# A change to a kernel

A Trainium2 kernel in Tile for eight cores. Each change is traced through the code before it is run; then its result is given, and at the end why.

## The inputs

From the reference program:

~~~python
kernel_name = 'mk_rec_standalone_d1_rec_r8_d2cd60'
_drawn_inputs = setup_float32
def setup_float32(seed: int=0):
    np.random.seed(seed)
    _w = jnp.asarray
    def _rec_inputs():
        import jax
        import jax.numpy as jnp
        _rk = jax.random.key(0)
        r_inputs = -7.10856e-05 + 0.999911 * jax.random.normal(jax.random.fold_in(_rk, 1), (2048, 128, 128), jnp.float32)
        return r_inputs
    r_inputs = _rec_inputs()
    def _L0_rec_setup():
        import jax, jax.numpy as jnp
        import numpy as np
        BS, F, E = (512, 128, 128)
        A, NH = (128, 2)
        key = jax.random.key(0)
        ks = jax.random.split(key, 12)
        s = 0.02
        return {'inputs': jax.random.normal(ks[0], (BS, F, E), dtype=jnp.float32), 'unary_w': jax.random.normal(ks[1], (NH, E), dtype=jnp.float32) * s, 'unary_b': jax.random.normal(ks[2], (NH,), dtype=jnp.float32) * s, 'wq_w': jax.random.normal(ks[3], (A, E), dtype=jnp.float32) * s, 'wq_b': jax.random.normal(ks[4], (A,), dtype=jnp.float32) * s, 'wk_w': jax.random.normal(ks[5], (A, E), dtype=jnp.float32) * s, 'wk_b': jax.random.normal(ks[6], (A,), dtype=jnp.float32) * s, 'wv_w': jax.random.normal(ks[7], (A, E), dtype=jnp.float32) * s, 'wv_b': jax.random.normal(ks[8], (A,), dtype=jnp.float32) * s, 'res_w': jax.random.normal(ks[9], (E, E), dtype=jnp.float32) * s, 'res_b': jax.random.normal(ks[10], (E,), dtype=jnp.float32) * s}
    _L0_rec_all = _L0_rec_setup()
    _L0_rec_in = {k: v for k, v in _L0_rec_all.items() if k in ('unary_w', 'unary_b', 'wq_w', 'wq_b', 'wk_w', 'wk_b', 'wv_w', 'wv_b', 'res_w', 'res_b')}
    del _L0_rec_all
    return {'r_inputs': r_inputs, 'L0_rec_unary_w': _L0_rec_in['unary_w'], 'L0_rec_unary_b': _L0_rec_in['unary_b'], 'L0_rec_wq_w': _L0_rec_in['wq_w'], 'L0_rec_wq_b': _L0_rec_in['wq_b'], 'L0_rec_wk_w': _L0_rec_in['wk_w'], 'L0_rec_wk_b': _L0_rec_in['wk_b'], 'L0_rec_wv_w': _L0_rec_in['wv_w'], 'L0_rec_wv_b': _L0_rec_in['wv_b'], 'L0_rec_res_w': _L0_rec_in['res_w'], 'L0_rec_res_b': _L0_rec_in['res_b']}
def setup_float32(seed=0):
    import zlib
    import numpy as np
    out = dict(_drawn_inputs(seed))
    spreads = {}
    factors = {'L0_rec_unary_b': 200.0,
     'L0_rec_wq_w': 8.0,
     'L0_rec_wq_b': 8.0,
     'L0_rec_wk_w': 8.0,
     'L0_rec_wk_b': 8.0}
    for name, (base, spread) in spreads.items():
        noise = np.random.default_rng([zlib.crc32(name.encode()), seed]).standard_normal(out[name].shape)
        drawn = base * np.exp(spread * noise) if base else spread * noise
        out[name] = jnp.asarray(drawn.astype(out[name].dtype))
    for name, factor in factors.items():
        out[name] = (out[name] * factor).astype(out[name].dtype)
    return out
def setup_inputs():
    return {k: jnp.asarray(v).astype(jnp.bfloat16) for k, v in setup_float32(0).items()}
~~~

## The kernel

This version passes the check below.

~~~python
from concourse import bass, mybir
from concourse.libnrt import logical_to_physical_core_id, PhysicalAddress
from concourse.kernels.custom_comms.operand import get_peer_info
BF = mybir.dt.bfloat16
F32 = mybir.dt.float32
AF = mybir.ActivationFunctionType
ALU = mybir.AluOpType
AX = mybir.AxisListType
NB = 6
CH = 1024
LEAD = 2
NG = 34
NG4 = 33
NG0 = 256 - 3 * NG - 4 * NG4
NGR = (NG0, NG, NG, NG, NG4, NG4, NG4, NG4)
CHUNKS = (NG // 2, NG - 2, NG)
FX = 8
LO, HI = 1e-25, 1e25
XB = 16
def input_shard_spec():
    return {}
def _pa(arm, rank):
    base = arm.logical - arm.logical % 8
    return PhysicalAddress.from_phys(
        logical_to_physical_core_id(base + rank, arm.node_id_4, trn_type="TRN2"), node_id=arm.node_id_4)
def kernel(tc, ins, outs):
    nc = tc.nc
    PE, DV, AC, PO = nc.tensor, nc.vector, nc.scalar, nc.gpsimd
    out = outs[0]
    x = ins["r_inputs"]
    outv = out[:, :, :].rearrange("(g h) f e -> g (h f e)", h=8)
    xg = x[:, :, :].rearrange("(g h) f e -> g (h f e)", h=8)
    pid = nc.sync.partition_id()
    is0 = (pid == 0)
    not0 = (pid > 0)
    far = (pid > 3)
    near = not0 * (pid < 4)
    base = nc.s_assert_within(not0 * (pid * NG - (NG - NG0)) - far * ((pid - 4) * (NG - NG4)), 0, 256 - NG,
                              skip_runtime_bounds_check_because="pid is in range(8)")
    from contextlib import ExitStack
    with ExitStack() as es:
        P1 = es.enter_context(tc.sbuf_pool(name="const", bufs=1))
        TP = es.enter_context(tc.sbuf_pool(name="tp", bufs=6))
        WP = es.enter_context(tc.sbuf_pool(name="wp", bufs=2))
        FP = es.enter_context(tc.sbuf_pool(name="fp", bufs=1))
        MP = es.enter_context(tc.sbuf_pool(name="mp", bufs=3))
        SP = es.enter_context(tc.sbuf_pool(name="sp", bufs=4))
        PQ = es.enter_context(tc.psum_pool(name="pq", bufs=2))
        PS = es.enter_context(tc.psum_pool(name="pst", bufs=2))
        PV = es.enter_context(tc.psum_pool(name="pv", bufs=1))
        PM = es.enter_context(tc.psum_pool(name="pm", bufs=2))
        xt_in = {}
        xring = [P1.tile([128, 4, 256], BF, name=f"x{k}") for k in range(XB)]
        def load_x(g):
            t = xt_in[g] = xring[g % XB]
            src = xg[bass.ds(base + g, 1)].flatten().rearrange("(c p f) -> p c f", p=128, f=256)
            if g == 0:
                for k in range(2):
                    nc.sync.dma_start(out=t[:, 2 * k:2 * k + 2], in_=src[:, 2 * k:2 * k + 2])
            else:
                nc.sync.dma_start(out=t[:], in_=src, **({} if g < NG0 else {"cond": not0 if g < NG4 else near}))
        es.enter_context(tc.manual_schedule(engines={mybir.EngineType.PE, mybir.EngineType.DVE, mybir.EngineType.Activation,
                                                     mybir.EngineType.SP, mybir.EngineType.Pool}))
        load_x(0)
        wraw = P1.tile([128, 4, 128], BF, name="wraw")
        bq2 = P1.tile([2, 2, 64], BF, name="bq2")
        bk2 = P1.tile([2, 2, 64], BF, name="bk2")
        bv2 = P1.tile([2, 64], BF, name="bv2")
        rb2 = P1.tile([2, 64], BF, name="rb2")
        uw = P1.tile([2, 128], BF, name="uw")
        wnames = ("L0_rec_wq_w", "L0_rec_wk_w", "L0_rec_wv_w", "L0_rec_res_w")
        for i in range(4):
            nc.scalar.dma_start(out=wraw[:, i, :], in_=ins[wnames[i]][:, :])
        zero = P1.tile([128, 512], BF, name="zero")
        DV.memset(zero[:], 0.0)
        warm = P1.tile([1, 1], F32, name="warm")
        DV.memset(warm[:], 0.0)
        AC.activation(warm[:], warm[:], AF.Exp)
        for g in range(1, XB):
            load_x(g)
        idb = P1.tile([128, 128], BF, name="idb")
        PO.memset(idb[:], 0.0)
        PO.affine_select(out=idb[:], in_=idb[:], compare_op=ALU.not_equal, fill=1.0, base=0,
                         pattern=[[-1, 128]], channel_multiplier=1)
        for t, n in ((bq2, "L0_rec_wq_b"), (bk2, "L0_rec_wk_b")):
            PO.dma_start(out=t[:], in_=ins[n][:].rearrange("(j o d) -> j o d", j=2, o=1).to_broadcast([2, 2, 64]))
        idf = P1.tile([128, 128], F32, name="idf")
        PO.memset(idf[:], 0.0)
        PO.affine_select(out=idf[:], in_=idf[:], compare_op=ALU.not_equal, fill=1.0, base=0,
                         pattern=[[-1, 128]], channel_multiplier=1)
        PO.dma_start(out=uw[:], in_=ins["L0_rec_unary_w"][:, :])
        for t, n in ((bv2, "L0_rec_wv_b"), (rb2, "L0_rec_res_b")):
            PO.dma_start(out=t[:], in_=ins[n][:].rearrange("(j d) -> j d", j=2))
        hm = P1.tile([128, 4], BF, name="hm")
        DV.memset(hm[:], 0.0)
        for c in range(4):
            DV.memset(hm[32 * c:32 * c + 32, c:c + 1], 1.0 / 64)
        jsum = P1.tile([2, 4, 32], BF, name="jsum")
        DV.memset(jsum[:], 64.0)
        DV.memset(jsum[:, :, 24:32], 0.0)
        rsel = P1.tile([2, 4, 32], BF, name="rsel")
        DV.memset(rsel[:], 0.0)
        wu = P1.tile([128, 8, 32], BF, name="wu")
        DV.memset(wu[:], 0.0)
        c2 = P1.tile([2, 2], BF, name="c2")
        DV.tensor_scalar(out=c2[:], in0=idf[0:2, 0:2], scalar1=-0.5, scalar2=None, op0=ALU.add)
        lsel = P1.tile([2, 128], BF, name="lsel")
        DV.tensor_copy(lsel[:].rearrange("p (l m) -> p l m", l=2), idf[0:2, 0:2].unsqueeze(2).to_broadcast([2, 2, 64]))
        DV.tensor_scalar(out=rsel[:, :, 24:26], in0=idf[0:2, 0:2].unsqueeze(1).to_broadcast([2, 4, 2]), scalar1=128.0,
                         scalar2=None, op0=ALU.mult)
        mpj = P1.tile([128, 4, 2], F32, name="mpj")
        DV.tensor_reduce(out=mpj[:], in_=idf[:].rearrange("p (a k j) -> p a j k", a=4, j=2), axis=AX.X, op=ALU.add)
        m16 = P1.tile([128, 16], F32, name="m16")
        DV.tensor_reduce(out=m16[:], in_=idf[:].rearrange("p (a k j) -> p k a j", a=4, j=2), axis=AX.XY, op=ALU.add)
        mask = P1.tile([128, 3, 2, 2, 64], BF, name="mask")
        m12 = P1.tile([128, 3, 2, 2], F32, name="m12")
        DV.tensor_tensor(out=m12[:].rearrange("p g s h -> p (g s h)"), in0=m16[:, 0:12],
                         in1=m16[:, 12:13].to_broadcast([128, 12]), op=ALU.add)
        for g4 in range(3):
            PO.tensor_copy(mask[:, g4], m12[:, g4].unsqueeze(3).to_broadcast([128, 2, 2, 64]))
        wT = P1.tile([128, 4, 128], BF, name="wT")
        wqT = [wT[:, 0, 0:64], wT[:, 0, 64:128]]
        wkT = [wT[:, 1, 0:64], wT[:, 1, 64:128]]
        wvT = [wT[:, 2, 0:64], wT[:, 2, 64:128]]
        wrT = wT[:, 3, :]
        wqa = P1.tile([128, 64], BF, name="wqa")
        wvs = P1.tile([128, 64], BF, name="wvs")
        bqc = P1.tile([128, 2], F32, name="bqc")
        bk = P1.tile([128, 2], F32, name="bk")
        bv = P1.tile([128, 64], F32, name="bv")
        bvs = P1.tile([128, 64], F32, name="bvs")
        uT = P1.tile([128, 2], BF, name="uT")
        def weights(i0, pw):
            pwb = pw.bitcast(BF)
            for i in range(2):
                PE.transpose(pwb[:, i * 128:(i + 1) * 128], wraw[:, i0 + i, :], idb[:])
            DV.tensor_copy(wT[:, i0:i0 + 2].rearrange("p a b -> p (a b)"), pwb[:, 0:256])
        def prep_qk():
            weights(0, PQ.tile([128, 512], F32, name="pq")[:])
            t64 = SP.tile([128, 64], F32, name="t64")
            DV.tensor_tensor(out=t64[:], in0=wqT[0], in1=wqT[1], op=ALU.add)
            DV.tensor_scalar(out=wqa[:], in0=t64[:], scalar1=0.5, scalar2=None, op0=ALU.mult)
        def prep_bias():
            pb = PQ.tile([128, 512], F32, name="pq")
            PE.matmul(pb[:, 0:2], lhsT=bq2[:].rearrange("p h d -> p (h d)"), rhs=c2[:], start=True, stop=True)
            PE.matmul(pb[:, 2:4], lhsT=bk2[:].rearrange("p h d -> p (h d)"), rhs=idb[0:2, 0:2], start=True, stop=True)
            DV.tensor_copy(bqc[:], pb[:, 0:2])
            DV.tensor_copy(bk[:], pb[:, 2:4])
        def prep_v(pw):
            weights(2, pw)
            t64 = SP.tile([128, 64], F32, name="t64")
            DV.tensor_tensor(out=t64[:], in0=wvT[0], in1=wvT[1], op=ALU.add)
            DV.tensor_scalar(out=wvs[:], in0=t64[:], scalar1=64.0, scalar2=None, op0=ALU.mult)
        def prep_u(pu):
            pub = pu.bitcast(BF)
            PE.matmul(pu[:, 64:128], lhsT=lsel[:], rhs=bv2[:], start=True, stop=True)
            PE.matmul(pu[:, 128:192], lhsT=jsum[:].rearrange("p a b -> p (a b)"), rhs=bv2[:], start=True, stop=False)
            PE.matmul(pu[:, 128:192], lhsT=rsel[:].rearrange("p a b -> p (a b)"), rhs=rb2[:], start=False, stop=True)
            PE.transpose(pub[:, 0:2], uw[:], idb[0:2, 0:2])
            DV.tensor_copy(bv[:], pu[:, 64:128])
            DV.tensor_copy(bvs[:], pu[:, 128:192])
            DV.tensor_copy(uT[:], pub[:, 0:2])
            for s in range(8):
                PO.tensor_copy(wu[:, s, 4 * s:4 * s + 4].rearrange("p (h j) -> p h j", h=2),
                               uT[:].unsqueeze(1).to_broadcast([128, 2, 2]))
        um2 = P1.tile([128, 2, 128], BF, name="um2")
        wz2 = P1.tile([128, 2, 64], BF, name="wz2")
        onec = P1.tile([128, 1], BF, name="onec")
        DV.memset(onec[:], 1.0)
        vts = []
        for k in range(3):
            v = P1.tile([128, 16, 65], BF, name=f"v{k}")
            PO.memset(v[:, :, 64:65], 1.0)
            vts.append(v)
        slots = [P1.tile([128, 7, CH + FX], BF, name=f"slot{i}") for i in range(NB)]
        fslot = slots[(NG - 1) % NB]
        PO.memset(fslot[:, :, CH:], 1.0)
        rv = P1.tile([128, NG, 2, 8], F32, name="rv")
        last = P1.tile([128, CH + FX], BF, name="last")
        DV.memset(last[:, CH:], 1.0)
        cc = es.enter_context(tc.collective(replica_groups=[list(range(8))], shared_outs=[s[:] for s in slots], sems=2 * NB + 1))
        arr, creds, junk = cc.sems[:NB], cc.sems[NB:2 * NB], cc.sems[2 * NB]
        mines = {}
        def exchange(r):
            mine, slot, w = mines.pop(r), slots[r % NB], (CH if r < NG - 1 else CH + FX)
            for arm in tc.SwitchCoreId([mybir.EngineType.Pool], n=128):
                rank = arm.logical % 8
                if rank:
                    pi = get_peer_info(arm.pa, _pa(arm, 0))
                    if r >= NB:
                        cc.wait_inc(creds[r % NB], 1, block_collective=True)
                    w0 = 0 if r < NGR[rank] else CH
                    cc.remote_dma(slot[:, rank - 1, w0:w], mine[:, w0:w], remote_sem=arr[r % NB], pid=pi.peer_pid,
                                  routing_id=pi.peer_routing_id, dma_engine_mask=pi.peer_dma_mask)
                else:
                    if r == 0:
                        cc.wait_entry_barrier(synchronizes=[slot[:]])
                    n, c = 0, r + LEAD
                    for q in range(1, 8):
                        s = _pa(arm, q)
                        n += bin(get_peer_info(s, arm.pa).peer_dma_mask).count("1")
                        if NB <= c < NG:
                            pi = get_peer_info(arm.pa, s)
                            m = pi.peer_dma_mask & -pi.peer_dma_mask
                            cc.remote_sem_update(creds[c % NB], pid=pi.peer_pid, routing_id=pi.peer_routing_id,
                                                 dma_engine_mask=m, release=[slots[c % NB][:]] if q == 1 else [],
                                                 local_sem=junk)
                    if r == NG - 1:
                        cc.wait_inc(junk, 7 * (NG - NB), block_collective=True)
                    cc.wait_inc(arr[r % NB], n, acquire=[slot[:]])
            for q in range(8):
                if r >= NGR[q]:
                    continue
                src = mine[:, 0:CH] if q == 0 else slot[:, q - 1, 0:CH]
                dst = outv[sum(NGR[:q]) + r].rearrange("(c p f) -> p c f", p=128, f=256)
                nc.sync.dma_start(out=dst, in_=src.rearrange("p (c f) -> p c f", f=256), cond=is0)
        def redo():
            xp = x[:, :, :].flatten().rearrange("(c p r e) -> c p r e", p=128, r=2, e=128)
            op = out[:, :, :].flatten().rearrange("(c p f) -> c p f", p=128, f=256)
            DV.memset(um2[:], 0.0)
            DV.memset(wz2[:], 0.0)
            with tc.For_i(0, 1024) as it:
                xi = FP.tile([128, 2, 128], BF, name="xi")
                nc.sync.dma_start(out=xi[:], in_=xp[bass.ds(it, 1)].rearrange("c p r e -> p (c r) e"))
                pt = pm()
                ptb = pt[:].bitcast(BF)
                for r in range(2):
                    PE.transpose(ptb[:, r * 128:(r + 1) * 128], xi[:, r, :], idb[:])
                xt = FP.tile([128, 256], BF, name="fxt")
                DV.tensor_copy(xt[:].rearrange("p (c r) -> p r c", r=2), ptb[:, 0:256].rearrange("p (r c) -> p r c", r=2))
                px = pm()
                for r in range(2):
                    PE.matmul(px[:, 0:4], lhsT=xi[:, r, :], rhs=hm[:], start=(r == 0), stop=(r == 1))
                xb = FP.tile([128, 16, 2], BF, name="fxb")
                DV.memset(xb[:], 0.0)
                DV.tensor_copy(xb[:, 0:4], px[:, 0:4].unsqueeze(2).to_broadcast([128, 4, 2]))
                pqb = pm()
                for h in range(2):
                    PE.matmul(pqb[64 * h:64 * h + 64, 0:2], lhsT=wqa[:], rhs=xb[:, h:4:2, 0], start=True, stop=True)
                qb = FP.tile([128, 2, 2], F32, name="fqb")
                DV.tensor_tensor(out=qb[:], in0=pqb[:, 0:2].unsqueeze(1).to_broadcast([128, 2, 2]),
                                 in1=bqc[:].unsqueeze(2).to_broadcast([128, 2, 2]), op=ALU.subtract)
                xh = xt[:].rearrange("p (s h f) -> p s h f", s=2, h=2)
                q = FP.tile([128, 2, 2, 64], BF, name="fq")
                k = FP.tile([128, 2, 2, 64], BF, name="fk")
                for j in range(2):
                    for w, dst in ((wqT, q), (wkT, k)):
                        pq = PQ.tile([128, 512], F32, name="pq")
                        for h in range(2):
                            PE.matmul(pq[64 * h:64 * h + 64, 0:128].rearrange("p (s f) -> p s f", s=2), lhsT=w[j],
                                      rhs=xh[:, :, h], start=True, stop=True)
                        pq3 = pq[:, 0:128].rearrange("p (s f) -> p s f", s=2)
                        if dst is q:
                            DV.tensor_tensor(out=q[:, :, j], in0=pq3, in1=qb[:, j].unsqueeze(2).to_broadcast([128, 2, 64]),
                                             op=ALU.subtract)
                        else:
                            AC.activation(k[:, :, j], pq3, AF.Identity, bias=bk[:, j:j + 1])
                pq = PQ.tile([128, 512], F32, name="pq")
                for c in range(4):
                    for l in range(2):
                        PE.matmul(pq[64 * l:64 * l + 64, c * 64:c * 64 + 64], lhsT=xh[:, c // 2, c % 2], rhs=wvT[l],
                                  start=True, stop=True)
                v = vts[0]
                DV.tensor_tensor(out=v[:, 0:4, 0:64], in0=pq[:, 0:256].rearrange("p (a b) -> p a b", b=64),
                                 in1=bv[:].unsqueeze(1).to_broadcast([128, 4, 64]), op=ALU.add)
                e = FP.tile([128, 2, 2, 128], BF, name="fe")
                nb = FP.tile([128, 2, 2], F32, name="fnb")
                pr = FP.tile([128, 2, 2, 128], BF, name="fp")
                for h in range(2):
                    ps = PS.tile([128, 512], F32, name="ps")
                    for s_ in range(2):
                        PE.matmul(ps[:, s_ * 128:(s_ + 1) * 128],
                                  lhsT=q[64 * h:64 * h + 64, s_].rearrange("p j f -> p (j f)"),
                                  rhs=k[64 * h:64 * h + 64, s_].rearrange("p l f -> p (l f)"), start=True, stop=True)
                    DV.tensor_reduce(out=nb[:, h], in_=ps[:, 0:256].rearrange("p (s m) -> p s m", s=2), axis=AX.X,
                                     op=ALU.max)
                    DV.tensor_scalar(out=nb[:, h], in0=nb[:, h], scalar1=-0.125, scalar2=None, op0=ALU.mult)
                    for s_ in range(2):
                        AC.activation(pr[:, h, s_], ps[:, s_ * 128:(s_ + 1) * 128], AF.Exp, scale=0.125, bias=nb[:, h, s_:s_ + 1])
                    pe = pm()
                    peb = pe[:].bitcast(BF)
                    for s_ in range(2):
                        PE.transpose(peb[:, s_ * 128:(s_ + 1) * 128], pr[:, h, s_], idb[:])
                    DV.tensor_copy(e[:, h].rearrange("p s n -> p (s n)"), peb[:, 0:256])
                pv = PV.tile([128, 2, 512], F32, name="pv")
                for r in range(2):
                    for j in range(2):
                        for c in range(4):
                            n0, o = j * 64 + r, (r * 2 + j) * 65
                            PE.matmul(pv[32 * c:32 * c + 32, 0, o:o + 65], lhsT=e[:, c % 2, c // 2, n0:n0 + 64 - r:2],
                                      rhs=v[:, c, :], start=True, stop=True, tile_position=(0, 32 * c))
                o4 = pv[:, 0, 0:260].rearrange("p (a b) -> p a b", b=65)
                ri = FP.tile([128, 4], F32, name="fri")
                DV.reciprocal(ri[:], o4[:, :, 64])
                tmp = FP.tile([128, 4, 64], F32, name="ftmp")
                DV.tensor_tensor(out=tmp[:], in0=o4[:, :, 0:64], in1=ri[:].unsqueeze(2).to_broadcast([128, 4, 64]),
                                 op=ALU.mult)
                pz = PQ.tile([128, 512], F32, name="pq")
                for s_ in range(2):
                    PE.matmul(pz[0:32, 0:128], lhsT=wu[:, s_, :], rhs=xt[:, s_ * 128:(s_ + 1) * 128], start=(s_ == 0),
                              stop=(s_ == 1))
                nm = FP.tile([32, 1], F32, name="fnm")
                DV.tensor_reduce(out=nm[:], in_=pz[0:32, 0:128], axis=AX.X, op=ALU.max, negate=True)
                ue = FP.tile([32, 128], BF, name="fue")
                us = FP.tile([32, 1], F32, name="fus")
                AC.activation(ue[:], pz[0:32, 0:128], AF.Exp, bias=nm[:], accum_out=us[:])
                ui = FP.tile([32, 1], F32, name="fui")
                DV.reciprocal(ui[:], us[:])
                DV.tensor_tensor(out=um2[0:32], in0=mask[0:32, 0].rearrange("p s h f -> p s (h f)"),
                                 in1=ue[:].unsqueeze(1).to_broadcast([32, 2, 128]), op=ALU.mult)
                pvs = pm()
                PE.matmul(pvs[0:32, 0:64], lhsT=xb[:].rearrange("p a b -> p (a b)"), rhs=wvs[:], start=True, stop=True)
                w0 = FP.tile([32, 64], F32, name="fw0")
                DV.tensor_tensor(out=w0[:], in0=pvs[0:32, 0:64], in1=bvs[0:32], op=ALU.add)
                DV.tensor_scalar(out=w0[:], in0=w0[:], scalar1=ui[:], scalar2=None, op0=ALU.mult)
                DV.tensor_tensor(out=wz2[0:32], in0=w0[:].unsqueeze(1).to_broadcast([32, 2, 64]),
                                 in1=mpj[0:32, 0].unsqueeze(2).to_broadcast([32, 2, 64]), op=ALU.mult)
                po = pm()
                for r in range(2):
                    o = po[:, r * 128:(r + 1) * 128]
                    PE.matmul(o, lhsT=um2[:].rearrange("p s a -> p (s a)")[:, r::2], rhs=wz2[:].rearrange("p j d -> p (j d)"),
                              start=True, stop=False)
                    PE.matmul(o, lhsT=xt[:, r:256:2], rhs=wrT, start=False, stop=True)
                ot = FP.tile([128, 256], BF, name="fot")
                DV.tensor_tensor(out=ot[:], in0=po[:, 0:256], in1=tmp[:].rearrange("p a b -> p (a b)"), op=ALU.add)
                nc.sync.dma_start(out=op[bass.ds(it, 1)].rearrange("c p f -> p (c f)"), in_=ot[:], cond=is0)
        S = {}
        def batch(g):
            return (0, 0) if g == 0 else ((g - 1) // 3 + 1, (g - 1) % 3)
        def groups(b):
            return [0] if b == 0 else [g for g in range(3 * b - 2, 3 * b + 1) if g < NG]
        def pm():
            return PM.tile([128, 512], F32, name="pm")
        done = set()
        def loaded(g):
            if g in done and g + XB < NG:
                load_x(g + XB)
            done.add(g)
        def pq():
            return PQ.tile([128, 512], F32, name="pq")
        def st_T(g, pt=None):
            xin = xt_in[g]
            d = S.setdefault(g, {})
            ptb = (PM.tile([128, 512], F32, name="pm")[:] if pt is None else pt).bitcast(BF)
            for p in range(4):
                for r in range(2):
                    PE.transpose(ptb[:, p * 256 + r * 128:p * 256 + (r + 1) * 128], xin[:, p, r * 128:(r + 1) * 128], idb[:])
            xt = TP.tile([128, 1024], BF, name="xt")
            AC.copy(xt[:].rearrange("p (a c r) -> p a r c", a=4, r=2), ptb.rearrange("p (a r c) -> p a r c", a=4, r=2))
            d["xt"] = xt
            loaded(g)
        def st_xb(g, small, copy=None):
            d = S.setdefault(g, {})
            xin = xt_in[g]
            px = small[:, 0:16]
            for p in range(4):
                for r in range(2):
                    PE.matmul(px[:, 4 * p:4 * p + 4], lhsT=xin[:, p, r * 128:(r + 1) * 128], rhs=hm[:],
                              start=(r == 0), stop=(r == 1))
            b, k = batch(g)
            if k == 0:
                S["xb", b] = TP.tile([128, 4, 4, 4, 2], BF, name="xb", bufs=3)
                DV.memset(S["xb", b][:, :, len(groups(b)):], 0.0)
            xb = S["xb", b]
            (copy or AC.copy)(xb[:, :, k], px.rearrange("p (a c) -> p a c", a=4).unsqueeze(3).to_broadcast([128, 4, 4, 2]))
            d["xb"] = xb
            loaded(g)
        def st_qb(g, small):
            d = S[g]
            pqb = small[:, 0:8]
            for h in range(2):
                PE.matmul(pqb[64 * h:64 * h + 64].rearrange("p (a s) -> p a s", a=4), lhsT=wqa[:],
                          rhs=d["xb"][:, :, batch(g)[1], h::2, 0], start=True, stop=True)
            qb = SP.tile([128, 2, 8], F32, name="qb", bufs=5)
            DV.tensor_tensor(out=qb[:], in0=pqb.unsqueeze(1).to_broadcast([128, 2, 8]),
                             in1=bqc[:].unsqueeze(2).to_broadcast([128, 2, 8]), op=ALU.subtract)
            d["qb"] = qb
        def xhead(d, h):
            return d["xt"][:].rearrange("p (s h f) -> p s h f", h=2, f=64)[:, :, h, :]
        def st_Q(g, j, pool=None):
            d = S[g]
            if j == 0:
                d["q"] = WP.tile([128, 8, 2, 64], BF, name="q")
            pq = PQ.tile([128, 512], F32, name="pq") if pool is None else pool.tile([128, 512], F32, name="ps")
            for h in range(2):
                PE.matmul(pq[64 * h:64 * h + 64, :].rearrange("p (a b) -> p a b", b=64), lhsT=wqT[j], rhs=xhead(d, h),
                          start=True, stop=True)
            DV.tensor_tensor(out=d["q"][:, :, j], in0=pq[:].rearrange("p (s f) -> p s f", s=8),
                             in1=d["qb"][:, j, :].unsqueeze(2).to_broadcast([128, 8, 64]), op=ALU.subtract)
        def st_K(g, l, pool=None):
            d = S[g]
            if l == 0:
                d["k"] = WP.tile([128, 8, 2, 64], BF, name="k")
            pq = PQ.tile([128, 512], F32, name="pq") if pool is None else pool.tile([128, 512], F32, name="ps")
            for h in range(2):
                PE.matmul(pq[64 * h:64 * h + 64, :].rearrange("p (a b) -> p a b", b=64), lhsT=wkT[l], rhs=xhead(d, h),
                          start=True, stop=True)
            AC.activation(d["k"][:, :, l], pq[:].rearrange("p (s f) -> p s f", s=8), AF.Identity, bias=bk[:, l:l + 1])
        def st_V(g, qd, pool=None):
            d = S[g]
            v = d["v"] = vts[g % 3]
            xt4 = d["xt"][:].rearrange("p (s h f) -> p s h f", s=8, h=2)
            pq = PQ.tile([128, 512], F32, name="pq") if pool is None else pm()
            for s in range(4):
                for h in range(2):
                    c = (s * 2 + h) * 64
                    for l in range(2):
                        PE.matmul(pq[64 * l:64 * l + 64, c:c + 64], lhsT=xt4[:, qd * 4 + s, h], rhs=wvT[l],
                                  start=True, stop=True)
            DV.tensor_tensor(out=v[:, qd * 8:qd * 8 + 8, 0:64], in0=pq[:].rearrange("p (a b) -> p a b", b=64),
                             in1=bv[:].unsqueeze(1).to_broadcast([128, 8, 64]), op=ALU.add)
        def st_E(g, qd):
            d = S[g]
            if qd == 0:
                d["e"] = WP.tile([128, 2, 8, 128], BF, name="e")
            pst = [PS.tile([128, 512], F32, name="ps") for _ in range(2)]
            for s in range(4):
                sm = qd * 4 + s
                for h in range(2):
                    PE.matmul(pst[h][:, s * 128:(s + 1) * 128],
                              lhsT=d["k"][64 * h:64 * h + 64, sm].rearrange("p l f -> p (l f)"),
                              rhs=d["q"][64 * h:64 * h + 64, sm].rearrange("p l f -> p (l f)"),
                              start=True, stop=True)
            for h in range(2):
                AC.activation(d["e"][:, h, qd * 4:qd * 4 + 4, :].rearrange("p s n -> p (s n)"), pst[h][:], AF.Exp, scale=0.125)
        def st_Z(b):
            gs = groups(b)
            pz = PQ.tile([128, 512], F32, name="pq")[:, 0:128]
            for sub in range(2 * len(gs)):
                for p in range(4):
                    PE.matmul(pz[32 * p:32 * p + 32], lhsT=wu[:, sub, :],
                              rhs=S[gs[sub // 2]]["xt"][:, (2 * p + sub % 2) * 128:(2 * p + sub % 2 + 1) * 128],
                              start=(sub == 0), stop=(sub == 2 * len(gs) - 1))
            nm = SP.tile([128, 1], F32, name="nm")
            DV.tensor_reduce(out=nm[:], in_=pz, axis=AX.X, op=ALU.max, negate=True)
            S["u", b] = [pz, nm]
        def st_ue(b):
            pz, nm = S["u", b]
            ue = SP.tile([128, 128], BF, name="ue")
            us = SP.tile([128, 1], F32, name="us")
            AC.activation(ue[:], pz, AF.Exp, bias=nm[:], accum_out=us[:])
            S["u", b] = [WP.tile([128, 3, 2, 128], BF, name="um"), us, ue]
            st_um(b, range(1))
        def st_um(b, g4s):
            um, ue = S["u", b][0], S["u", b][2]
            for g4 in g4s:
                PO.tensor_tensor(out=um[:, g4], in0=mask[:, g4].rearrange("p s h f -> p s (h f)"),
                                 in1=ue[:].unsqueeze(1).to_broadcast([128, 2, 128]), op=ALU.mult)
        def st_vs(b, small):
            pvs = small[:, 64:128]
            for h in range(2):
                PE.matmul(pvs[64 * h:64 * h + 64], lhsT=S["xb", b][:].rearrange("p a g c j -> p (a g c j)")[:, 64 * h:64 * h + 64],
                          rhs=wvs[:], start=True, stop=True)
            S["w0", b] = pvs
        def st_w0(b):
            w0 = SP.tile([128, 64], F32, name="w0")
            DV.tensor_tensor(out=w0[:], in0=S["w0", b], in1=bvs[:], op=ALU.add)
            S["w0", b] = w0
        def st_wz(b):
            um, us, ue = S["u", b]
            ui = SP.tile([128, 1], F32, name="ui")
            DV.reciprocal(ui[:], us[:])
            ri = SP.tile([128, 8], F32, name="ri")
            PO.tensor_scalar(out=ri[:], in0=mpj[:].rearrange("p a j -> p (a j)"), scalar1=ui[:], scalar2=None, op0=ALU.mult)
            wz = SP.tile([128, 4, 2, 64], BF, name="wz")
            PO.tensor_tensor(out=wz[:].rearrange("p a j d -> p (a j) d"), in0=S["w0", b][:].unsqueeze(1).to_broadcast([128, 8, 64]),
                             in1=ri[:].unsqueeze(2).to_broadcast([128, 8, 64]), op=ALU.mult)
            S["u", b] = (um, wz, ue)
        def st_check(k):
            v = rv[:, 0 if k == 0 else CHUNKS[k - 1]:CHUNKS[k]].rearrange("p g a b -> p (g a b)")
            mm = SP.tile([128, 2], F32, name="mm")
            DV.tensor_reduce(out=mm[:, 0:1], in_=v, axis=AX.X, op=ALU.min)
            DV.tensor_reduce(out=mm[:, 1:2], in_=v, axis=AX.X, op=ALU.max)
            lo = SP.tile([128, 1], F32, name="lo")
            DV.tensor_scalar(out=lo[:], in0=mm[:, 0:1], scalar1=LO, scalar2=None, op0=ALU.is_ge)
            DV.scalar_tensor_tensor(out=last[:, CH + k:CH + k + 1], in0=mm[:, 1:2], scalar=HI, in1=lo[:],
                                    op0=ALU.is_le, op1=ALU.mult)
        def st_PV(g, hf):
            d = S[g]
            pv = PV.tile([128, 2, 512], F32, name="pv")
            for pp in range(2):
                p = hf * 2 + pp
                for r in range(2):
                    for j in range(2):
                        for c in range(4):
                            s, h = c // 2, c % 2
                            sm = 2 * p + s
                            n0 = j * 64 + r
                            o = (r * 2 + j) * 65
                            PE.matmul(pv[32 * c:32 * c + 32, pp, o:o + 65], lhsT=d["e"][:, h, sm, n0:n0 + 64 - r:2],
                                      rhs=d["v"][:, sm * 2 + h, :], start=True, stop=True, tile_position=(0, 32 * c))
            o4 = pv[:, :, 0:260].rearrange("p q (a b) -> p q a b", b=65)
            ri = rv[:, g, hf].rearrange("p (q a) -> p q a", q=2)
            DV.reciprocal(ri, o4[:, :, :, 64])
            d["o4"] = o4, ri
        def st_norm(g, hf):
            d = S[g]
            o4, ri = d["o4"]
            tmp = d["tmp", hf] = WP.tile([128, 2, 4, 64], BF, name="tmp", bufs=4)
            DV.tensor_tensor(out=tmp[:], in0=o4[:, :, :, 0:64],
                             in1=ri.unsqueeze(3).to_broadcast([128, 2, 4, 64]), op=ALU.mult)
            if hf == 1 and g + 1 in CHUNKS:
                st_check(CHUNKS.index(g + 1))
        def st_add(g, hf):
            d = S[g]
            if hf == 0:
                mines[g] = MP.tile([128, CH], BF, name="mine") if g < NG - 1 else last
            (PO if g < NG - 1 else DV).tensor_tensor(out=mines[g][:, hf * 512:hf * 512 + 512], in0=d["rs", hf][:],
                             in1=d["tmp", hf][:].rearrange("p q a b -> p (q a b)"), op=ALU.add)
        def st_R(g, hf):
            d = S[g]
            b, g4 = batch(g)
            um, wz = S["u", b][:2]
            pr = PM.tile([128, 512], F32, name="pm")
            p4 = pr[:].rearrange("p (q r a) -> p r q a", q=2, r=2)
            for r in range(2):
                PE.matmul(p4[:, r], lhsT=um[:, g4].rearrange("p s a -> p (s a)")[:, r::2],
                          rhs=wz[:, hf * 2:hf * 2 + 2].rearrange("p q j d -> p q (j d)"), start=(r == 0), stop=False,
                          skip_group_check=True)
            for pp in range(2):
                p = hf * 2 + pp
                for r in range(2):
                    PE.matmul(p4[:, r, pp], lhsT=d["xt"][:, p * 256 + r:(p + 1) * 256:2], rhs=wrT, start=False, stop=True,
                              skip_group_check=True)
            rs = d["rs", hf] = SP.tile([128, 512], BF, name="rs")
            if hf == 0:
                AC.copy(rs[:], pr[:])
            else:
                DV.tensor_copy(rs[:], pr[:])
        T = st_T
        def PVn(g, hf):
            st_PV(g, hf)
            st_norm(g, hf)
        pd = PV.tile([128, 2, 512], F32, name="pv")
        def warm_up(k):
            for i in range(k):
                PE.matmul(pd[:, 0, :], lhsT=zero[:, 0:128], rhs=zero[:], start=True, stop=True)
        warm_up(7)
        prep_qk()
        T(0)
        st_xb(0, pm())
        T(1, pd[:, 1, :])
        prep_bias()
        prep_v(pq()[:])
        st_K(0, 0)
        st_qb(0, pm())
        st_Q(0, 0, PS)
        st_K(0, 1, PS)
        st_Q(0, 1)
        prep_u(pd[:, 0, :])
        st_xb(1, pm())
        st_V(0, 0)
        T(2)
        st_V(0, 1)
        st_qb(1, pm())
        st_xb(2, pm())
        for t in range(NG + 1):
            n, b, f, z = t + 1, t - 1, t + 3, t + 2
            q_ok, e_ok, f_ok = n < NG, t < NG, f < NG
            u = (z + 2) // 3 if t else 0
            z_ok = z < NG and (t == 0 or z % 3 == 0 or z == NG - 1)
            if q_ok:
                st_K(n, 0)
                st_V(n, 0, PM)
                st_Q(n, 0)
            if e_ok:
                st_E(t, 0)
            if t:
                st_PV(b, 0)
            if z < NG:
                small = pm()
                if z_ok:
                    st_vs(u, small)
                st_qb(z, small)
                if z_ok:
                    st_w0(u)
            if t:
                st_norm(b, 0)
            if q_ok:
                st_V(n, 1, PM)
                st_K(n, 1)
                st_Q(n, 1)
            if e_ok:
                st_E(t, 1)
            if t:
                st_PV(b, 1)
            if z_ok:
                st_Z(u)
            if t:
                st_norm(b, 1)
            if z_ok:
                st_ue(u)
            if t:
                st_R(b, 0)
                st_add(b, 0)
                st_R(b, 1)
            if z_ok:
                st_wz(u)
            if f_ok:
                st_xb(f, pq(), DV.tensor_copy)
            if t:
                st_add(b, 1)
            if z_ok:
                st_um(u, range(1, len(groups(u))))
            if f_ok:
                T(f)
            if t:
                exchange(b)
        okr = P1.tile([128, 2], BF, name="okr")
        DV.tensor_reduce(out=okr[:, 0:1], in_=fslot[:, :, CH:],
                         axis=AX.XY, op=ALU.min)
        DV.tensor_reduce(out=okr[:, 1:2], in_=last[:, CH:], axis=AX.X, op=ALU.min)
        ok = P1.tile([128, 1], BF, name="ok")
        DV.tensor_tensor(out=ok[:], in0=okr[:, 0:1], in1=okr[:, 1:2], op=ALU.mult)
        pc = pm()
        PE.matmul(pc[0:1, 0:1], lhsT=ok[:], rhs=onec[:], start=True, stop=True)
        cnt = P1.tile([1, 1], mybir.dt.int32, name="cnt")
        DV.tensor_copy(cnt[:], pc[0:1, 0:1])
        nok = nc.values_load(cnt[0:1, 0:1], min_val=0, max_val=128)
        with tc.If(nok < 128, preferred_fallthrough_block=False):
            redo()
~~~

## The check

Each version is built for the chip and then run in the instruction-level simulator with its race detector on. The run must end, and the outputs must be finite and agree with the reference within bounds. A version can fail by a data race, a semaphore race, a deadlock, NaN or inf, wrong values, a read of memory that it has not written, or a refusal by the build. The simulator fills memory that was never written with NaN and refuses most reads of bytes that still belong to an earlier tile. Tile gives a tile its slot at its first write; tiles of one tag take their slots in the order in which the code first writes them, while other ready work may be reordered; a deadlock over slots is found when the kernel is built. The race detector takes semaphore waits and drains, with what follows from them, as order. Queue order serves between TensorE's matmuls and transposes, except in the row-tile case below; on another engine it does not order a compute instruction's write after an earlier compute instruction's read, whatever the distance. It also counts as data races, when nothing orders them, two engines on one PSUM bank and 32-partition quadrant, reads included; two matmuls from different row tiles of one tiling mode into one bank and quadrant; and two Pool instructions in which different Q7 cores both read or both write the same 16 partitions, the cores being counted from each operand's start partition. A wait on an engine's compute instruction covers its earlier compute instructions. Most reads of SBUF or PSUM bytes last written under another tensor's name are refused, padding included.

## Change 1, to the kernel above

~~~diff
--- before.py
+++ after.py
@@ -9,8 +9,8 @@
 NB = 6
 CH = 1024
 LEAD = 2
-NG = 34
-NG4 = 33
+NG = 35
+NG4 = 34
 NG0 = 256 - 3 * NG - 4 * NG4
 NGR = (NG0, NG, NG, NG, NG4, NG4, NG4, NG4)
 CHUNKS = (NG // 2, NG - 2, NG)
@@ -58,7 +58,7 @@
                 for k in range(2):
                     nc.sync.dma_start(out=t[:, 2 * k:2 * k + 2], in_=src[:, 2 * k:2 * k + 2])
             else:
-                nc.sync.dma_start(out=t[:], in_=src, **({} if g < NG0 else {"cond": not0 if g < NG4 else near}))
+                nc.sync.dma_start(out=t[:], in_=src, **({} if g < max(NG0, XB) else {"cond": not0 if g < NG4 else near}))
         es.enter_context(tc.manual_schedule(engines={mybir.EngineType.PE, mybir.EngineType.DVE, mybir.EngineType.Activation,
                                                      mybir.EngineType.SP, mybir.EngineType.Pool}))
         load_x(0)
@@ -178,8 +178,8 @@
         rv = P1.tile([128, NG, 2, 8], F32, name="rv")
         last = P1.tile([128, CH + FX], BF, name="last")
         DV.memset(last[:, CH:], 1.0)
-        cc = es.enter_context(tc.collective(replica_groups=[list(range(8))], shared_outs=[s[:] for s in slots], sems=2 * NB + 1))
-        arr, creds, junk = cc.sems[:NB], cc.sems[NB:2 * NB], cc.sems[2 * NB]
+        cc = es.enter_context(tc.collective(replica_groups=[list(range(8))], shared_outs=[s[:] for s in slots], sems=3 * NB + 1))
+        arr, creds, junk = (cc.sems[:NB], cc.sems[NB:2 * NB]), cc.sems[2 * NB:3 * NB], cc.sems[3 * NB]
         mines = {}
         def exchange(r):
             mine, slot, w = mines.pop(r), slots[r % NB], (CH if r < NG - 1 else CH + FX)
@@ -190,15 +190,15 @@
                     if r >= NB:
                         cc.wait_inc(creds[r % NB], 1, block_collective=True)
                     w0 = 0 if r < NGR[rank] else CH
-                    cc.remote_dma(slot[:, rank - 1, w0:w], mine[:, w0:w], remote_sem=arr[r % NB], pid=pi.peer_pid,
+                    cc.remote_dma(slot[:, rank - 1, w0:w], mine[:, w0:w], remote_sem=arr[rank > 3][r % NB], pid=pi.peer_pid,
                                   routing_id=pi.peer_routing_id, dma_engine_mask=pi.peer_dma_mask)
                 else:
                     if r == 0:
                         cc.wait_entry_barrier(synchronizes=[slot[:]])
-                    n, c = 0, r + LEAD
+                    n, c = [0, 0], r + LEAD
                     for q in range(1, 8):
                         s = _pa(arm, q)
-                        n += bin(get_peer_info(s, arm.pa).peer_dma_mask).count("1")
+                        n[q > 3] += bin(get_peer_info(s, arm.pa).peer_dma_mask).count("1")
                         if NB <= c < NG:
                             pi = get_peer_info(arm.pa, s)
                             m = pi.peer_dma_mask & -pi.peer_dma_mask
@@ -207,7 +207,8 @@
                                                  local_sem=junk)
                     if r == NG - 1:
                         cc.wait_inc(junk, 7 * (NG - NB), block_collective=True)
-                    cc.wait_inc(arr[r % NB], n, acquire=[slot[:]])
+                    cc.wait_inc(arr[0][r % NB], n[0], acquire=[slot[:, 0:3]])
+                    cc.wait_inc(arr[1][r % NB], n[1], acquire=[slot[:, 3:7]])
             for q in range(8):
                 if r >= NGR[q]:
                     continue
@@ -505,7 +506,7 @@
             d = S[g]
             if hf == 0:
                 mines[g] = MP.tile([128, CH], BF, name="mine") if g < NG - 1 else last
-            (PO if g < NG - 1 else DV).tensor_tensor(out=mines[g][:, hf * 512:hf * 512 + 512], in0=d["rs", hf][:],
+            (PO if 0 < g < NG - 2 else DV).tensor_tensor(out=mines[g][:, hf * 512:hf * 512 + 512], in0=d["rs", hf][:],
                              in1=d["tmp", hf][:].rearrange("p q a b -> p (q a b)"), op=ALU.add)
         def st_R(g, hf):
             d = S[g]
~~~

### Trace

1. Inventory, in diff order.
- `NG`, `NG4` become 35 and 34. This touches `NG0`, `NGR`, `CHUNKS`, `base`, `rv`, `fslot`, the loop, the batches and the credits.
- `load_x` drops the condition for `g < max(NG0, XB)`. It touches the `xring` tiles.
- The collective takes `3 * NB + 1` semaphores, and `arr` becomes a pair of lists.
- `remote_dma` picks `arr[rank > 3][r % NB]`.
- `n` becomes a pair of counts.
- One wait becomes two, which acquire `slot[:, 0:3]` and `slot[:, 3:7]`.
- `st_add` runs on Vector for g = 0, 33, 34 and on Pool for 1 to 32. It touches `mine`, `rs`, `tmp`.

2. Partition of the work. `NG0` = 256 - 105 - 136 = 15 and `NGR` = (15, 35, 35, 35, 34, 34, 34, 34), which sums to 256. `base` per pid is 0, 15, 50, 85, 120 (140 - 20 - 0), 154, 188, 222. The output offsets `sum(NGR[:q])` are 0, 15, 50, 85, 120, 154, 188, 222, so they agree. The assertion's upper bound is 256 - 35 = 221, while pid 7 has 222. The old numbers were 223 against 222, so the excess of one is unchanged and carries `skip_runtime_bounds_check_because`. Pid 7 would reach row 256 only at g = 34, and there `cond` is `near`, which is 0 for it. Its last real read is 222 + 33 = 255.

3. Is an x tile read on core 0 before it is written? `XB` is 16 and core 0 owns 15 groups. With `g < NG0`, g = 15 would be conditional on `not0`, and `x15` would stay unwritten on core 0 although every core computes all 35 groups. `max(NG0, XB)` = 16 makes g = 0..15 unconditional. Row 15 exists in `xg` for core 0. From g = 16 a skipped load leaves group g - 16, which is finite data under the same name. At g = 34 the far cores find group 18 in `x2`. Closed.

4. Are those surplus results kept out of the output? On core 0, `if r >= NGR[q]: continue` stops q = 0 at r = 15. On far cores at r = 34, `w0 = CH`, so only the eight flag columns travel.

5. The batches. Groups 1..33 formerly filled batches 1..11. Now `batch(34)` = (12, 0) and `groups(12)` = [34], a partial batch.
At t = 31, z = 33 and u = 35 // 3 = 11. At t = 32, z = 34 = NG - 1 and u = 36 // 3 = 12. Two batches therefore fall in neighbouring trips.
`st_xb(34)` at t = 31 allocates the `xb` of batch 12 and clears entries 1..3 with `[:, :, len(groups(b)):]`. `st_vs(12)` at t = 32 reads it fully written.
`st_Z(12)` runs sub = 0, 1 with start at 0 and stop at 1. Rows for absent groups get zeros from `wu`, so their exponentials are 1 and the sum is 128. `st_um(12, range(1, 1))` is empty and only `g4` = 0 is read. Batch 0 has the same one-group shape.

6. Can the close pair deadlock on slots? `um` has 2 buffers. `st_ue(11)` at t = 31 takes batch 9's, whose last reader is `st_R(27, 1)` at t = 28. `st_ue(12)` at t = 32 takes batch 10's, last read by `st_R(30, 1)` at t = 31. Both readers precede the writer in the code. `xb` has 3: batch 12 takes batch 9's, last read by `st_vs(9)` at t = 25. `wz`, `w0`, `ue`, `us` have 4 each. `xt` lives from t - 1 to t + 3, five of 6. No cycle.

7. Checks and flags. `CHUNKS` = (17, 33, 35), so `st_check` fires at g = 16, 32, 34 over `rv` entries 0..16, 17..32, 33..34. `rv` grows by 64 bytes. `fslot` is now `slots[4]` (34 % 6), and round 34 uses slot 4. Its flag columns are set to 1.0 by Pool. Earlier rounds 4, 10, 16, 22, 28 write only columns 0..CH, so the first remote flag write is round 34. That follows the credit given in exchange(32) with `release=[slots[4][:]]`. Ordered.

8. Credits. Rank 0 sends for c = 6..34 at r = 4..32, which is 29 rounds of 7. The wait is for 7 * (35 - 6) = 203. Senders wait for r = 6..34, 29 times. Equal.

9. The split arrival semaphores. Senders 1..3 raise `arr[0]` and 4..7 raise `arr[1]`, by `rank > 3`. The waiter sums with `n[q > 3]` over the same ranks. Indices 0..11 are arrivals, 12..17 credits, 18 junk, of 19. Could round r + 6 raise a semaphore before the wait of round r passes? Its senders need the credit given in exchange(r + 4), behind both waits of round r on rank 0's Pool. Each wait counts the full increments of every peer in its set, so no partial arrival meets it. The Trainium skill's DMA page says only the full increment means that data landed, and this holds per set.

10. Do readers have the right acquire? The output DMA for q reads `slot[:, q - 1]`: q = 1..3 gives 0..2, q = 4..7 gives 3..6. The two acquires cover seven entries with no gap. The final `fslot[:, :, CH:]` reduce overlaps both. The release still names the whole slot.

11. `st_add` on Vector. `rs` is bf16 and `tmp` fp32, both SBUF from partition 0, so no two-quadrant hazard arises. At g = 0, `rs` and `tmp` come from ScalarE and Vector, and `mine` is fresh.
At g = 33, `mine` reuses group 30's slot (33 % 3 = 0), so Vector at t = 34 must hold until exchange(30)'s remote and output DMAs have read it. Does Pool need later Vector work for that? Exchange(30) needs the credit from exchange(28), and Pool through exchange(32) needs Vector work only through t = 33. Other cores' rounds up to 32 do not need rank 0's Vector at 34 either. g = 34 uses `last`, on Vector as before. How the builder tracks a remote DMA's completion for another engine is not printed; the tile's dependence is the ordinary write after read.

12. Weighing. The riskiest new accesses are core 0's use of `x15`, closed by `max(NG0, XB)`, and Vector's write into a `mine` slot that DMAs still read, closed by the tile dependence on exchange(30) with no cycle. The partial last batch is handled by `z == NG - 1` and the clearing memset. No fault is found in the printed lines. The forecast is that the version passes, with residual doubt in the unseen collective code for split acquires.

Verdict before the run: it passes the check (chance of passing: 82 in 100).

### Result

The version passed the check.

## Why change 1 passed

A near version read memory that it had not written, or went out of bounds:

~~~text
concourse.bass_interp.WorkerFailure: Worker process crashed during simulation: 1 (exit code 1)
Worker 1 raised RuntimeError: Attempt to read data for sbuf tensor x15_141 (id: 21) accessed memory that's uninitialized
~~~

From that version to this one (the hunks that bear on the fault; 4 others are left out):

~~~diff
--- before.py
+++ after.py
@@ -59,5 +59,5 @@
                     nc.sync.dma_start(out=t[:, 2 * k:2 * k + 2], in_=src[:, 2 * k:2 * k + 2])
             else:
-                nc.sync.dma_start(out=t[:], in_=src, **({} if g < NG0 else {"cond": not0 if g < NG4 else near}))
+                nc.sync.dma_start(out=t[:], in_=src, **({} if g < max(NG0, XB) else {"cond": not0 if g < NG4 else near}))
         es.enter_context(tc.manual_schedule(engines={mybir.EngineType.PE, mybir.EngineType.DVE, mybir.EngineType.Activation,
                                                      mybir.EngineType.SP, mybir.EngineType.Pool}))
~~~

The place most likely to break was core 0's share. `NG0` is 256 - 105 - 136 = 15, below `XB` = 16, yet every core computes all 35 groups. A load under `not0` is skipped on core 0, so `x15` needs a first write that core 0 does not skip: `g < max(NG0, XB)` makes g = 0..15 unconditional.

The near version kept `g < NG0`; g = 15 then took `cond` = `not0`, and core 0 read `x15` unwritten in `st_xb(15)`. Its message names `x15_141` as uninitialized. Worker 1 is likely a process number, since pid 1 does load that tile. In the kernel before the change `NG0` was 22, so the same condition covered all 16 tiles. The deciding rule, that most reads of never-written memory are refused, comes from the check and the message.

The split arrivals also hold, although `cc.wait_inc` without `block_collective=True` only declares a count and holds no engine. Output DMAs of both halves wait through their acquires, and the credit's `release=[slots[c % NB][:]]` waits for those DMAs before round r + 6 may be sent. The near run shows nothing about the split or `st_add`: it ended at this fault, and its four other differing hunks are not printed.

The trace in hindsight. Step 3 decided it, closing `x15` with `max(NG0, XB)`. False steps:
- 3: "a skipped load leaves group g - 16"; on core 0 at g = 32..34 the tiles hold groups 0..2.
- 6: "last read by `st_vs(9)`"; `st_qb(27)` follows it at t = 25.
- 9: "behind both waits of round r on rank 0's Pool"; those waits hold no engine. `release=` on the credit, through the output DMAs, gives the order.
- 11: "`tmp` fp32"; it is `BF`. "remote and output DMAs"; at r = 30 only the remote DMA reads `mine`, since `NGR[0]` is 15.

Step 11 named unprinted tracking of the remote DMA, and step 12 the split acquires; the pass settles both for the simulator. A chip run: not run.

To carry over. When a change of work shares lowers one core's count of loads, compare it with the ring's depth: every ring tile that this core still computes on needs a first write that this core does not skip.
